# A change to a kernel

A Trainium2 kernel in Tile for eight cores. Each change is traced through the code before it is run; then its result is given, and at the end why.

## The inputs

From the reference program:

~~~python
kernel_name = 'mk_seq_preln_d1_jaxref_r2_464dff'
~~~

The reference program's inputs, by name, type and shape, before any split over the cores:

~~~text
L0_attn_x: bfloat16 [8, 1024, 512]
L0_attn_Wd_q_w: bfloat16 [512, 256]
L0_attn_Wd_q_b: bfloat16 [256]
L0_attn_Wu_q_w: bfloat16 [256, 512]
L0_attn_Wu_q_b: bfloat16 [512]
L0_attn_Wq_r_w: bfloat16 [256, 512]
L0_attn_Wq_r_b: bfloat16 [512]
L0_attn_Wk_r_w: bfloat16 [512, 512]
L0_attn_Wk_r_b: bfloat16 [512]
L0_attn_Wd_kv_w: bfloat16 [512, 256]
L0_attn_Wd_kv_b: bfloat16 [256]
L0_attn_Wu_k_w: bfloat16 [256, 512]
L0_attn_Wu_k_b: bfloat16 [512]
L0_attn_Wu_v_w: bfloat16 [256, 512]
L0_attn_Wu_v_b: bfloat16 [512]
L0_attn_Wo_w: bfloat16 [512, 512]
L0_attn_Wo_b: bfloat16 [512]
L0_ffn_W_r: bfloat16 [512, 512]
L0_ffn_W_k: bfloat16 [512, 512]
L0_ffn_W_v: bfloat16 [512, 512]
L0_ffn_mu_r: bfloat16 [512]
L0_ffn_mu_k: bfloat16 [512]
~~~

## The kernel

This version passes the check below.

~~~python
import numpy as np
from concourse import mybir
BF = mybir.dt.bfloat16
F16 = mybir.dt.float16
F32 = mybir.dt.float32
I32 = mybir.dt.int32
AF = mybir.ActivationFunctionType
OP = mybir.AluOpType
AX = mybir.AxisListType
S, D, H, DH = 1024, 512, 16, 32
NT = S // 128
SCALE = float(1.0 / np.sqrt(528.0))
EPS = 1e-5
ALPHA = 3.6
SQRT_MAGIC = 0x1FBD1DF5
CHUNKS = [(0, 256), (256, 256), (512, 256), (768, 128), (896, 128)]
GROUPS = [1, 2, 3, 0]
PERIOD = 4
def input_shard_spec():
    return {"L0_attn_x": (("core_a", "core_b", "hbm"), None, None)}
def _tables():
    pos = np.arange(S, dtype=np.float32)[:, None]
    ids = np.arange(D // 2, dtype=np.float32)
    theta = (np.float32(10000.0) ** (-2.0 * ids) / (D // 2)).astype(np.float32)
    r = pos * theta[None, :]
    cos, sin = np.cos(r).astype(np.float32), np.sin(r).astype(np.float32)
    tab = np.zeros((128, S), np.float32)
    for i in range(16):
        tab[2 * i] = cos[:, i] - 1.0
        tab[2 * i + 1] = cos[:, i] - 1.0
        tab[32 + 2 * i] = -sin[:, i]
        tab[32 + 2 * i + 1] = sin[:, i]
    tab[64:] = tab[:64]
    fold = np.zeros((128, 2, 128), np.float32)
    for i in range(32):
        for k in range(2):
            fold[64 * k + i, k, i] = 1.0
            fold[64 * k + 32 + i, k, i] = 1.0
    ind = np.zeros((128, 128), np.float32)
    for p in range(128):
        b = (p // 32) ^ 1
        ind[p, 32 * b:32 * b + 32] = ALPHA * ALPHA
    return tab, fold, ind, np.eye(128, dtype=np.float32)
def kernel(tc, ins, outs):
    nc = tc.nc
    out = outs[0]
    I = lambda n: ins["L0_attn_" + n]
    npdt = lambda d: mybir.dt.np(d)
    tab, fold, ind, eye = _tables()
    tab_d = nc.inline_tensor(tab, name="rope_tab")
    fold_d = nc.inline_tensor(fold.astype(npdt(F16)), name="fold_tab")
    eyeh_d = nc.inline_tensor(eye.astype(npdt(F16)), name="eye_h")
    eyeb_d = nc.inline_tensor(eye.astype(npdt(BF)), name="eye_b")
    ind_d = nc.inline_tensor(ind, name="ind_tab")
    with (
        tc.sbuf_pool(name="const", bufs=1) as cp,
        tc.sbuf_pool(name="act", bufs=1) as ap,
        tc.sbuf_pool(name="work", bufs=2) as wp,
        tc.sbuf_pool(name="pexp", bufs=7) as pexp,
        tc.psum_pool(name="pss", bufs=2) as pss,
        tc.psum_pool(name="psa", bufs=2) as psa,
        tc.psum_pool(name="psx", bufs=2) as psx,
    ):
        x_sb = ap.tile([128, NT, D], BF, name="x_sb")
        xv = I("x")[0].rearrange("(t p) d -> p t d", p=128)
        def xload(t, n):
            nc.sync.dma_start(out=x_sb[:, t:t + n, :], in_=xv[:, t:t + n, :])
        def cload(shape, dt, src, name, eng=None):
            t = cp.tile(shape, dt, name=name)
            (eng or nc.sync).dma_start(out=t[:], in_=src)
            return t
        def wload(name, kt, n, eng=None):
            return cload([128, kt, n], BF, I(name).rearrange("(k p) n -> p k n", p=128), "w_" + name, eng)
        def bload(ap_, n, name, eng=None):
            return cload([128, n], BF, ap_.rearrange("(k p) -> p k", p=128), "b_" + name, eng)
        def tload(src, kt, name, eng):
            w = cp.tile([128, kt, 512], BF, name=name)
            for k in range(kt):
                eng.dma_start_transpose(w[:, k, :], src[:, k * 128:(k + 1) * 128])
            return w
        xload(0, 2)
        wdkvT = tload(I("Wd_kv_w"), 2, "wdkvT", nc.scalar)
        eyeh = cload([128, 128], F16, eyeh_d[:, :], "eyeh")
        wukv = cp.tile([128, 4, 512], BF, name="wukv")
        wuk, wuv = wukv[:, 0:2, :], wukv[:, 2:4, :]
        nc.scalar.dma_start(out=wuk, in_=I("Wu_k_w").rearrange("(k p) n -> p k n", p=128))
        xload(2, 2)
        eyeb = cload([128, 128], BF, eyeb_d[:, :], "eyeb")
        wkr = cp.tile([128, 4, 512], BF, name="wkr")
        nc.scalar.dma_start(out=wkr[:], in_=I("Wk_r_w").rearrange("(k p) n -> p k n", p=128))
        xload(4, 2)
        wdq = wload("Wd_q_w", 4, 256, nc.scalar)
        b_dq = bload(I("Wd_q_b"), 2, "dq", nc.scalar)
        xload(6, 2)
        wuqr = cp.tile([128, 4, 512], BF, name="wuqr")
        wuq, wqr = wuqr[:, 0:2, :], wuqr[:, 2:4, :]
        nc.sync.dma_start(out=wuq, in_=I("Wu_q_w").rearrange("(k p) n -> p k n", p=128))
        nc.sync.dma_start(out=wqr, in_=I("Wq_r_w").rearrange("(k p) n -> p k n", p=128))
        indt = cload([128, 128], F32, ind_d[:, :], "indt")
        b_uq = bload(I("Wu_q_b"), 4, "uq")
        b_qr = bload(I("Wq_r_b"), 4, "qr")
        wdkv = wload("Wd_kv_w", 4, 256)
        nc.sync.dma_start(out=wuv, in_=I("Wu_v_w").rearrange("(k p) n -> p k n", p=128))
        b_dkv = bload(I("Wd_kv_b"), 2, "dkv")
        b_uv = bload(I("Wu_v_b"), 4, "uv")
        b_o = cload([1, 512], BF, I("Wo_b")[None, :], "b_o")
        wo = wload("Wo_w", 4, 512)
        tabt = cload([128, S], F32, tab_d[:, :], "tabt")
        foldt = cload([128, 2, 128], F16, fold_d[:, :, :], "foldt")
        rbt = {}
        for nm in ("Wq_r_b", "Wk_r_b"):
            rbt[nm] = cload([1, 32], BF, I(nm)[0:32][None, :], "rbt" + nm)
        mu_r = bload(ins["L0_ffn_mu_r"], 4, "mur")
        mu_k = bload(ins["L0_ffn_mu_k"], 4, "muk")
        mhalf = cp.tile([128, 8], F32, name="mhalf")
        nc.gpsimd.memset(mhalf[:], -0.5)
        tiny = cp.tile([128, 8], F32, name="tiny")
        nc.gpsimd.memset(tiny[:], 0.0)
        nc.scalar.activation(tiny[:], tiny[:], AF.Exp)
        q_aug = ap.tile([128, 8, S], F16, name="q_aug")
        k_aug = ap.tile([128, 8, S], F16, name="k_aug")
        neg2 = float(np.array([-1.0, -1.0], np.float16).view(np.float32)[0])
        def aug_init(g, eng):
            for a in range(2):
                r0 = 64 * a + 32
                eng.memset(q_aug[r0:r0 + 32, 2 * g:2 * g + 2, :].bitcast(F32), 0.0)
                eng.memset(k_aug[r0:r0 + 32, 2 * g:2 * g + 2, :].bitcast(F32), neg2)
        onerow = cp.tile([1, 512], F16, name="onerow")
        v_aug = ap.tile([128, NT, H, 33], F16, name="v_aug")
        xnT = ap.tile([128, 4, S], F16, name="xnT", tag="ev0")
        xb = x_sb[:].bitcast(F16)
        xn2T = ap.tile([128, 4, 16 + S], F16, name="xn2T")
        rcall = ap.tile([128, 128], F32, name="rcall")
        wqS = cp.tile([128, 2, 512], F16, name="wqS")
        ctall = ap.tile([128, 4, S], F16, name="ctall", tag="ev1")
        ctq, ckv = ctall[:, 0:2, :], ctall[:, 2:4, :]
        wkE = cp.tile([128, 4, 512], F16, name="wkE")
        scn = [0]
        def scratch(shape=(128, 512), dt=F32):
            scn[0] += 1
            pool, tag = ((pss, "sc"), (psx, "px"), (psx, "px"), (pss, "sc"), (psx, "px"), (psa, "av"))[scn[0] % 5]
            return pool.tile(list(shape), dt, name="scr", tag=tag)
        GA = GROUPS[0]
        def fold(g, pre=False):
            p = (scratch() if pre else misc()).rearrange("p (c n) -> p c n", c=4)
            cs = slice(g * 128, g * 128 + 128)
            for c in range(4):
                for j in range(2):
                    nc.tensor.matmul(p[:, c, :], wdkvT[:, j, c * 128:(c + 1) * 128], wuk[:, j, cs], start=(j == 0), stop=False)
                nc.tensor.matmul(p[:, c, :], eyeb[:], wkr[:, c, cs], start=False, stop=True)
            if pre:
                nc.scalar.copy(wkE[:, :, cs], p[:])
            else:
                nc.vector.tensor_copy(wkE[:, :, cs], p[:])
        mv = ap.tile([128, NT, 2], F32, name="mv")
        ve1 = ap.tile([128, NT], F32, name="ve1")
        rs1 = ap.tile([128, NT], F32, name="rs1")
        def ln_stats(t, n):
            for u in range(t, t + n):
                st = wp.tile([128, 6], F32, name="st")
                nc.vector.bn_stats(st[:], x_sb[:, u, :])
                nc.vector.bn_aggr(mv[:, u, :], st[:])
            nc.vector.tensor_scalar_add(ve1[:, t:t + n], mv[:, t:t + n, 1], EPS)
            nc.gpsimd.tensor_tensor(rs1[:, t:t + n], ve1[:, t:t + n], mhalf[:, 0:n], op=OP.pow)
        xns = {}
        def ln_x(t):
            xn = wp.tile([128, D], F16, name="xn", bufs=4)
            nc.vector.tensor_scalar(xn[:], x_sb[:, t, :], mv[:, t, 0:1], rs1[:, t:t + 1], op0=OP.subtract, op1=OP.mult)
            xns[t] = xn
        def ln_t(t):
            xn = xns[t]
            pt = scratch((128, 4, 128), F16)
            for c in range(4):
                nc.tensor.transpose(pt[:, c, :], xn[:, c * 128:(c + 1) * 128], eyeh[:])
            nc.scalar.copy(xnT[:, :, t * 128:(t + 1) * 128], pt[:])
        bqv = cp.tile([128, 4], F32, name="bqv")
        bdt = cp.tile([128, 4], F32, name="bdt")
        bdf = {"q": bdt[:, 0:2], "kv": bdt[:, 2:4]}
        def bias_prep():
            for cs in (slice(GA * 128, GA * 128 + 128), slice(0, GA * 128), slice(GA * 128 + 128, 512)):
                if cs.stop > cs.start:
                    nc.gpsimd.tensor_tensor(wqS[:, :, cs], wuq[:, :, cs], wqr[:, :, cs], op=OP.add)
        kst_t, qst_t, ind_t, mean_t, rope_t = {}, {}, {}, {}, {}
        tailst = {"on": False, "n": 0}
        def misc(dt=F32):
            if tailst["on"]:
                tailst["n"] += 1
                if tailst["n"] % 2:
                    return pss.tile([128, 512], dt, name="pxs", tag="sc")
            return psx.tile([128, 512], dt, name="px", tag="px")
        def evac(o, p):
            if tailst["on"]:
                nc.scalar.copy(o, p)
            else:
                nc.vector.tensor_copy(o, p)
        def ct_unit(kind, m, half, new=misc, pre=False):
            w, dst, b = (wdq, ctq, b_dq) if kind == "q" else (wdkv, ckv, b_dkv)
            cols = slice(half * 512, (half + 1) * 512)
            p = new()
            for c in range(4):
                nc.tensor.matmul(p[:], w[:, c, m * 128:(m + 1) * 128], xnT[:, c, cols], start=(c == 0), stop=(c == 3))
            if pre and m == 0:
                nc.scalar.activation(dst[:, m, cols], p[:], AF.Identity, bias=bdf[kind][:, m:m + 1])
            else:
                nc.vector.tensor_scalar_add(dst[:, m, cols], p[:], bdf[kind][:, m:m + 1])
        def slots(dst, g, half):
            cols = slice(half * 512, (half + 1) * 512)
            return [dst[64 * (j % 2):64 * (j % 2) + 32, 2 * g + j // 2, cols] for j in range(4)]
        def k_unit(g, half, new=misc, pre=False):
            p = new()
            cols = slice(half * 512, (half + 1) * 512)
            extra = rope_t.get(half) if g == 0 else None
            for c in range(4):
                nc.tensor.matmul(p[:], wkE[:, c, g * 128:(g + 1) * 128], xnT[:, c, cols], start=(c == 0), stop=(c == 3 and extra is None))
            if extra is not None:
                nc.tensor.matmul(p[:], foldt[:, 1, :], extra[:], start=False, stop=True)
            if half == 0:
                st = wp.tile([128, 6], F32, name="kst")
                nc.vector.bn_stats(st[:], p[:])
                kmv = wp.tile([128, 3], F32, name="kmv", bufs=4)
                nc.vector.bn_aggr(kmv[:, 0:2], st[:])
                iv = wp.tile([128, 128], BF, name="iv", bufs=4)
                nc.vector.tensor_scalar(iv[:], indt[:], kmv[:, 1:2], None, op0=OP.mult)
                ind_t[g], mean_t[g] = iv, kmv
                nc.vector.tensor_scalar(kmv[:, 2:3], kmv[:, 0:1], -1.0, None, op0=OP.mult)
            kmv = mean_t[g]
            ks = wp.tile([128, 512], F16, name="ks")
            if pre:
                nc.scalar.activation(ks[:], p[:], AF.Identity, bias=kmv[:, 2:3])
            else:
                nc.vector.tensor_scalar(ks[:], p[:], kmv[:, 0:1], None, op0=OP.subtract)
            def put():
                for j, d in enumerate(slots(k_aug, g, half)):
                    if pre:
                        nc.vector.tensor_copy(d, ks[32 * j:32 * j + 32, :])
                    else:
                        nc.sync.dma_start(out=d, in_=ks[32 * j:32 * j + 32, :])
            if pre == "late":
                return put
            put()
        def q_unit(g, half, new=misc, pre=False):
            p = new()
            cols = slice(half * 512, (half + 1) * 512)
            extra = rope_t.get(half) if g == 0 else None
            for c in range(2):
                nc.tensor.matmul(p[:], wqS[:, c, g * 128:(g + 1) * 128], ctq[:, c, cols], start=(c == 0), stop=(c == 1 and extra is None))
            if extra is not None:
                nc.tensor.matmul(p[:], foldt[:, 0, :], extra[:], start=False, stop=True)
            sq = wp.tile([128, 512], BF, name="sq", bufs=2)
            qst_t[(g, half)] = sq
            qs = wp.tile([128, 512], F16, name="qs")
            if pre:
                nc.scalar.activation(qs[:], p[:], AF.Identity, bias=bqv[:, g:g + 1])
            else:
                nc.vector.tensor_scalar_add(qs[:], p[:], bqv[:, g:g + 1])
            nc.vector.tensor_tensor(sq[:], qs[:], qs[:], op=OP.mult)
            for j, d in enumerate(slots(q_aug, g, half)):
                if pre:
                    nc.vector.tensor_copy(d, qs[32 * j:32 * j + 32, :])
                else:
                    nc.sync.dma_start(out=d, in_=qs[32 * j:32 * j + 32, :])
        def m_unit(g, half, new=misc, pre=False, c0=0, c1=512):
            p = new()
            cs = slice(c0, c1)
            nc.tensor.matmul(p[:, cs], ind_t[g][:], qst_t[(g, half)][:, cs], start=True, stop=True)
            y = wp.tile([128, 512], I32, name="my", bufs=1)
            nc.vector.tensor_scalar(y[:, cs], p[:, cs].bitcast(I32), 1, None, op0=OP.logical_shift_right)
            nc.vector.tensor_scalar(y[:, cs], y[:, cs], float(SQRT_MAGIC), None, op0=OP.add)
            mr = wp.tile([128, 512], F16, name="mr", bufs=2)
            nc.vector.tensor_scalar(mr[:, cs], y[:, cs].bitcast(F32), 60000.0, None, op0=OP.min)
            cols = slice(half * 512 + c0, half * 512 + c1)
            for j in range(4):
                a, b = j % 2, 32 * (j ^ 1)
                d = q_aug[64 * a + 32:64 * a + 33, 2 * g + j // 2, cols]
                if not pre:
                    nc.sync.dma_start(out=d, in_=mr[b:b + 1, cs])
                elif j < 2 and c0 == 0:
                    nc.scalar.copy(d, mr[b:b + 1, cs])
                else:
                    nc.vector.tensor_copy(d, mr[b:b + 1, cs])
        def v_unit(g, half, new=misc):
            p = new()
            for i in range(4):
                t = 4 * half + i
                for c in range(2):
                    nc.tensor.matmul(p[:, i * 128:(i + 1) * 128], ckv[:, c, t * 128:(t + 1) * 128], wuv[:, c, g * 128:(g + 1) * 128],
                                     start=(c == 0), stop=(c == 1))
            nc.vector.tensor_copy(v_aug[:, 4 * half:4 * half + 4, 4 * g:4 * g + 4, 0:32], p.rearrange("p (i h d) -> p i h d", i=4, d=32))
        wrs, wT = {}, {}
        def rope_setup():
            wk0 = cp.tile([128, 4, 64], F16, name="wk0")
            wq0 = cp.tile([128, 2, 64], F16, name="wq0")
            br = cp.tile([1, 128], F16, name="br_all")
            def spread(dst, src, o):
                nc.gpsimd.tensor_copy(dst[:, :, o:o + 32], src)
                sv = src.rearrange("p k (i e) -> p k i e", e=2)
                dv = dst[:, :, o + 32:o + 64].rearrange("p k (i e) -> p k i e", e=2)
                nc.gpsimd.tensor_copy(dv[:, :, :, 0:1], sv[:, :, :, 1:2])
                nc.gpsimd.tensor_copy(dv[:, :, :, 1:2], sv[:, :, :, 0:1])
            spread(wq0, wqr[:, :, 0:32], 0)
            spread(wk0, wkr[:, :, 0:32], 0)
            brv = br[:].rearrange("p (k n) -> p k n", k=1)
            spread(brv, rbt["Wq_r_b"][:].rearrange("p (k n) -> p k n", k=1), 0)
            spread(brv, rbt["Wk_r_b"][:].rearrange("p (k n) -> p k n", k=1), 64)
            wrs.update(k0=wk0, q0=wq0, b=br)
        def rope_unit(half):
            cols = slice(half * 512, (half + 1) * 512)
            p = misc()
            nc.tensor.matmul(p[:], wrs["b"][:], onerow[:], start=True, stop=False, skip_group_check=True)
            for c in range(2):
                nc.tensor.matmul(p[0:64, :], wrs["q0"][:, c, :], ctq[:, c, cols], start=False, stop=(c == 1), skip_group_check=True)
            for c in range(4):
                nc.tensor.matmul(p[64:128, :], wrs["k0"][:, c, :], xnT[:, c, cols], start=False, stop=(c == 3), skip_group_check=True)
            d = wp.tile([128, 512], F16, name="rd", bufs=2)
            nc.vector.tensor_tensor(d[:], p[:], tabt[:, cols], op=OP.mult)
            rope_t[half] = d
        def bias_unit2():
            bvb = wp.tile([128, 4, 128], F16, name="bvb", bufs=1)
            nc.vector.tensor_copy(bvb[:], b_uv[:].rearrange("p (m o) -> p m o", o=1).broadcast_to([128, 4, 128]))
            bo16 = wp.tile([1, 512], F16, name="bo16", bufs=1)
            nc.vector.tensor_copy(bo16[:], b_o[:])
            return bvb, bo16
        def bias_unit3(bvb, bo16):
            p = misc()
            for m in range(4):
                nc.tensor.matmul(p[:], bvb[:, m, :], wo[:, m, :], start=(m == 0), stop=False)
            nc.tensor.matmul(p[:], onerow[:, 0:128], bo16[:], start=False, stop=True)
            bb = wp.tile([128, 512], F32, name="bb", bufs=1)
            nc.vector.tensor_copy(bb[:], p[:])
            for t in range(NT):
                nc.gpsimd.tensor_tensor(xb[:, t, :], x_sb[:, t, :], bb[:], op=OP.add)
        pts, avp, o_t = {}, {}, {}
        def qk(key):
            ci, g, ti = key
            q0, qn = CHUNKS[ci]
            kpt = 512 // qn
            kb, pj = kpt * (ti // 2), ti % 2
            sc = pss.tile([128, 2, 512], F32, name="sc", tag="sc")
            for ki in range(kpt):
                kt = kb + ki
                for a in range(2):
                    r = slice(64 * a, 64 * a + 64)
                    nc.tensor.matmul(sc[:, a, ki * qn:(ki + 1) * qn], k_aug[r, 2 * g + pj, kt * 128:(kt + 1) * 128],
                                     q_aug[r, 2 * g + pj, q0:q0 + qn], start=True, stop=True)
            pe = pexp.tile([128, 2, 512], BF, name="pe")
            nc.scalar.activation(pe[:], sc[:], AF.Exp, scale=SCALE)
            pts[key] = pe
        def av(key):
            ci, g, ti = key
            q0, qn = CHUNKS[ci]
            kpt, nt = 512 // qn, qn // 128
            kb, pj = kpt * (ti // 2), ti % 2
            if ti == 0:
                avp[(ci, g)] = psa.tile([128, nt, 4, 33], F32, name="av", tag="av")
            acc = avp[(ci, g)]
            pe = pts.pop(key)
            for ki in range(kpt):
                kt = kb + ki
                for a in range(2):
                    j = 2 * pj + a
                    for u in range(nt):
                        first = kt == 0 and ti == 0 and a == 0 and u == 0 and ki == 0
                        nc.tensor.matmul(acc[:, u, j, :], pe[:, a, ki * qn + u * 128:ki * qn + (u + 1) * 128], v_aug[:, kt, 4 * g + j, :],
                                         start=first, stop=(kt == NT - 1), skip_group_check=True)
            if ti == 2 * (NT // kpt) - 1:
                if ci not in o_t:
                    o_t[ci] = wp.tile([128, nt, D], F16, name="o_t", bufs=3)
                base = (q0 // 128) * 16 + g * 4 * nt
                rc = rcall[:, base:base + 4 * nt].rearrange("p (u j) -> p u j", u=nt)
                nc.vector.reciprocal(rc, acc[:, :, :, 32])
                nc.vector.tensor_tensor(o_t[ci][:, :, g * 128:(g + 1) * 128].rearrange("p u (j d) -> p u j d", d=32), acc[:, :, :, 0:32],
                                        rc.rearrange("p u (j o) -> p u j o", o=1).broadcast_to([128, nt, 4, 32]), op=OP.mult)
                return (ci, g)
            return None
        def post(ci, tail=False):
            q0, qn = CHUNKS[ci]
            nt = qn // 128
            t0 = q0 // 128
            stt = {}
            ot = o_t[ci]
            units = []
            def oT_unit(u):
                pt = misc(F16).rearrange("p (c q) -> p c q", c=4)
                for c in range(4):
                    nc.tensor.transpose(pt[:, c, :], ot[:, u, c * 128:(c + 1) * 128], eyeh[:])
                o = wp.tile([128, 4, 128], F16, name="oT", bufs=3)
                evac(o[:], pt)
                stt[("oT", u)] = o
            def wo_unit(u):
                p = misc()
                o = stt[("oT", u)]
                for c in range(4):
                    nc.tensor.matmul(p[:], o[:, c, :], wo[:, c, :], start=(c == 0), stop=(c == 3))
                x1 = wp.tile([128, D], F32, name="x1", bufs=4)
                nc.vector.tensor_tensor(x1[:], p[:], xb[:, t0 + u, :], op=OP.add)
                stt[("x1", u)] = x1
                st = wp.tile([128, 6], F32, name="st")
                nc.vector.bn_stats(st[:], x1[:])
                mv2 = wp.tile([128, 2], F32, name="mv2")
                nc.vector.bn_aggr(mv2[:], st[:])
                ve = wp.tile([128, 1], F32, name="ve2")
                nc.vector.tensor_scalar_add(ve[:], mv2[:, 1:2], EPS)
                rs = wp.tile([128, 1], F32, name="rs2")
                nc.gpsimd.tensor_tensor(rs[:], ve[:], mhalf[:, 0:1], op=OP.pow)
                stt[("ln", u)] = (mv2, rs)
            def xn_unit(u):
                mv2, rs = stt[("ln", u)]
                x1 = stt[("x1", u)]
                xn = wp.tile([128, D], F16, name="xn", bufs=4)
                nc.vector.tensor_scalar(xn[:], x1[:], mv2[:, 0:1], rs[:], op0=OP.subtract, op1=OP.mult)
                stt[("xn", u)] = xn
            def xT_unit(u):
                pt = misc(F16).rearrange("p (c q) -> p c q", c=4)
                xn = stt[("xn", u)]
                for c in range(4):
                    nc.tensor.transpose(pt[:, c, :], xn[:, c * 128:(c + 1) * 128], eyeh[:])
                evac(xn2T[:, :, 16 + (t0 + u) * 128:16 + (t0 + u + 1) * 128], pt)
                if u == nt - 1:
                    mix()
            def mix():
                xc = xn2T[:, :, 16 + q0:16 + q0 + qn]
                xp = xn2T[:, :, 15 + q0:15 + q0 + qn]
                dd = wp.tile([128, 4, qn], F16, name="dd", tag="dd", bufs=1)
                nc.vector.tensor_tensor(dd[:], xc, xp, op=OP.subtract)
                xk = wp.tile([128, 4, qn], F16, name="xk", tag="xk", bufs=1)
                for c in range(4):
                    nc.vector.scalar_tensor_tensor(xk[:, c, :], dd[:, c, :], mu_k[:, c:c + 1], xn2T[:, c, 15 + q0:15 + q0 + qn], op0=OP.mult, op1=OP.add)
                xr = wp.tile([128, 4, qn], F16, name="xr", tag="xr", bufs=1)
                for c in range(4):
                    nc.vector.scalar_tensor_tensor(xr[:, c, :], dd[:, c, :], mu_r[:, c:c + 1], xn2T[:, c, 15 + q0:15 + q0 + qn], op0=OP.mult, op1=OP.add)
                stt["xk"], stt["xr"] = xk, xr
                stt["ka"] = wp.tile([128, 4, qn], BF, name="ka", tag="ka", bufs=1)
            mper = 512 // qn
            def k_u(i):
                p = misc()
                for mi in range(mper):
                    m = i * mper + mi
                    for c in range(4):
                        nc.tensor.matmul(p[:, mi * qn:(mi + 1) * qn], wT["W_k"][:, c, m * 128:(m + 1) * 128], stt["xk"][:, c, :],
                                         start=(c == 0), stop=(c == 3))
                kr = wp.tile([128, 512], BF, name="kr")
                if tailst["on"]:
                    nc.scalar.activation(kr[:], p[:], AF.Relu)
                else:
                    nc.vector.tensor_scalar_max(kr[:], p[:], 0.0)
                eng = nc.vector if tailst["on"] else nc.gpsimd
                eng.tensor_tensor(stt["ka"][:, i * mper:(i + 1) * mper, :].rearrange("p m q -> p (m q)"), kr[:], kr[:], op=OP.mult)
            def r_u(u):
                p = misc()
                for c in range(4):
                    nc.tensor.matmul(p[:], stt["xr"][:, c, u * 128:(u + 1) * 128], wT["W_r"][:, c, :], start=(c == 0), stop=(c == 3))
                th = wp.tile([128, 512], BF, name="th", bufs=3)
                nc.scalar.activation(th[:], p[:], AF.Tanh, scale=0.5)
                stt[("th", u)] = th
            def v_u(u):
                p = misc()
                for c in range(4):
                    nc.tensor.matmul(p[:], stt["ka"][:, c, u * 128:(u + 1) * 128], wT["W_v"][:, c, :], start=(c == 0), stop=(c == 3))
                w_ = wp.tile([128, 512], F32, name="w_", bufs=1)
                nc.vector.scalar_tensor_tensor(w_[:], stt[("th", u)][:], 1.0, p[:], op0=OP.add, op1=OP.mult)
                mine = wp.tile([128, D], BF, name="mine", bufs=4)
                nc.vector.scalar_tensor_tensor(mine[:], w_[:], 0.5, stt[("x1", u)][:], op0=OP.mult, op1=OP.add)
                send(u, mine)
            def send(u, mine):
                every = ap.tile([128, 8, D], BF, name="every", tag="ev%d" % ((sent[0] + 2) % 3))
                sent[0] += 1
                dst = every[:]
                with tc.collective(replica_groups=[list(range(8))], shared_outs=[dst], sems=1) as cc:
                    (recv,) = cc.sems
                    inc = cc.remote_dma_broadcast_einops(dst, mine[:], remote_sem=recv, repeat="R p f -> S p R f")
                    cc.wait_inc(recv, inc, acquire=[dst])
                nc.sync.dma_start(out=out.rearrange("r (t p) d -> p r t d", p=128)[:, :, t0 + u, :], in_=every[:])
            for u in range(nt):
                units.append((2 if u == 0 else 0, lambda u=u: oT_unit(u)))
            for u in range(nt):
                units.append((1 if u == 0 else 0, lambda u=u: wo_unit(u)))
            for u in range(nt):
                units.append((2 if u == 0 else 0, lambda u=u: xn_unit(u), 0))
            for u in range(nt):
                units.append((1 if u == 0 else 0, lambda u=u: xT_unit(u)))
            for i in range(4 // mper):
                units.append((2 if i == 0 else 0, lambda i=i: k_u(i)))
            for u in range(nt):
                units.append((0, lambda u=u: r_u(u)))
            for u in range(nt):
                units.append((1 if u == 0 else 0, lambda u=u: v_u(u)))
            return units
        def first_group():
            g = GROUPS[0]
            aug_init(g, nc.gpsimd)
            nc.gpsimd.memset(v_aug[:, :, :, 32:33], 1.0)
            ln_stats(0, 2)
            ln_stats(2, 2)
            fold(g, True)
            ln_x(0)
            ln_x(1)
            ln_t(0)
            ln_t(1)
            ln_stats(4, 2)
            ln_x(2)
            ln_x(3)
            ln_t(2)
            ln_t(3)
            ln_stats(6, 2)
            for t in range(4, 8):
                ln_x(t)
            nc.vector.tensor_copy(bdf["q"], b_dq[:])
            nc.vector.tensor_add(bqv[:], b_uq[:], b_qr[:])
            bias_prep()
            put_k = k_unit(g, 0, scratch, "late")
            ct_unit("q", 0, 0, scratch, True)
            ct_unit("q", 1, 0, scratch, True)
            ln_t(4)
            ln_t(5)
            put_k()
            nc.vector.tensor_copy(bdf["kv"], b_dkv[:])
            q_unit(g, 0, scratch, True)
            ln_t(6)
            ln_t(7)
            m_unit(g, 0, scratch, True, 0, 256)
            ct_unit("kv", 0, 0, scratch, True)
            ct_unit("kv", 1, 0, scratch, True)
            nc.gpsimd.memset(onerow[:], 1.0)
            nc.gpsimd.memset(xn2T[:, :, 0:16], 0.0)
            for gg in GROUPS[1:]:
                aug_init(gg, nc.gpsimd)
            rope_setup()
        def ffn_load():
            for nm in ("W_k", "W_r", "W_v"):
                w = cp.tile([128, 4, 512], BF, name="wT_" + nm)
                for k in range(4):
                    nc.sync.dma_start_transpose(w[:, k, :], ins["L0_ffn_" + nm][:, k * 128:(k + 1) * 128])
                wT[nm] = w
        order = []
        for g in GROUPS:
            order += [(0, g), (1, g)]
        for ci in range(2, len(CHUNKS)):
            order += [(ci, g) for g in GROUPS]
        keys = []
        for ci, g in order:
            kpt = 512 // CHUNKS[ci][1]
            keys += [(ci, g, ti) for ti in range(2 * (NT // kpt))]
        queues, slot, sent = [], [0], [0]
        def chain(units):
            queues.append({"u": list(units), "ready": slot[0]})
        held = {}
        need = {}
        high, low = [], []
        def mark(key, q):
            need[key] = (q, len(q))
        high += [(0, lambda: v_unit(GA, 0))]
        mark(("av", 0, GA, 0), high)
        high += [(0, lambda: k_unit(GA, 1, misc, True))]
        mark((0, GA, 4), high)
        high += [(0, lambda: m_unit(GA, 0, misc, True, 256, 512))]
        mark((1, GA, 0), high)
        high += [(0, lambda m=m: ct_unit("kv", m, 1)) for m in range(2)]
        high += [(0, lambda: v_unit(GA, 1))]
        mark(("av", 0, GA, 4), high)
        for g in GROUPS[1:]:
            if g == 0:
                high += [(0, lambda m=m: ct_unit("q", m, 1)) for m in range(2)]
                high += [(0, lambda: rope_unit(0)), (0, lambda: rope_unit(1))]
            high += [(0, lambda g=g: fold(g)), (0, lambda g=g: q_unit(g, 0)), (0, lambda g=g: k_unit(g, 0)),
                     (0, lambda g=g: k_unit(g, 1)), (0, lambda g=g: m_unit(g, 0))]
            mark((0, g, 0), high)
            high += [(0, lambda g=g: v_unit(g, 0)), (0, lambda g=g: v_unit(g, 1))]
            mark(("av", 0, g, 0), high)
            if g == GROUPS[1]:
                high += [(0, lambda: held.update(b=bias_unit2()) or bias_unit3(*held["b"]))]
        ffn_load()
        for i, g in enumerate(GROUPS):
            low += [(0, lambda g=g: q_unit(g, 1))]
            if i > 0:
                low += [(1, lambda g=GROUPS[i - 1]: m_unit(g, 1))]
                mark((2, GROUPS[i - 1], 0), low)
        low += [(1, lambda: m_unit(GROUPS[-1], 1))]
        mark((2, GROUPS[-1], 0), low)
        total = {id(high): len(high), id(low): len(low)}
        def force(key):
            if key in need:
                q, n = need[key]
                u = queues[0 if q is high else 1]["u"]
                while total[id(q)] - len(u) < n:
                    u.pop(0)[1]()
        chain(high)
        chain(low)
        def run_filler():
            s = slot[0]
            for qd in queues:
                while qd["u"] and len(qd["u"][0]) == 3 and s >= qd["ready"] + qd["u"][0][0]:
                    qd["u"].pop(0)[1]()
                    qd["ready"] = s
                if qd["u"] and len(qd["u"][0]) == 2 and s >= qd["ready"] + qd["u"][0][0]:
                    qd["u"].pop(0)[1]()
                    qd["ready"] = s + 1
                    return True
            return False
        E = mybir.EngineType
        with tc.manual_schedule(engines={E.PE, E.Activation, E.DVE, E.Pool}):
            first_group()
            done = set()
            def av_batch(ks):
                for k in ks:
                    force(("av",) + k)
                    fin = av(k)
                    if fin:
                        done.add(fin)
                        ci = fin[0]
                        if all((ci, g) in done for g in GROUPS):
                            chain(post(ci))
            prev, pos, credit = [], 0, 0.0
            while pos < len(keys):
                cur = keys[pos:pos + 2]
                credit = min(credit + (2.0 if pos < 16 else 1.6), 2.0)
                pos += 2
                for k in cur:
                    force(k)
                    qk(k)
                slot[0] += 1
                if credit >= 1.0 and run_filler():
                    credit -= 1.0
                av_batch(prev)
                slot[0] += 1
                if credit >= 1.0 and run_filler():
                    credit -= 1.0
                prev = cur
            av_batch(prev)
            tailst["on"] = True
            while any(qd["u"] for qd in queues):
                slot[0] += 1
                run_filler()
~~~

## The check

Each version is built for the chip and then run in the instruction-level simulator with its race detector on. The run must end, and the outputs must be finite and agree with the reference within bounds. A version can fail by a data race, a semaphore race, a deadlock, NaN or inf, wrong values, a read of memory that it has not written, or a refusal by the build. The simulator fills memory that was never written with NaN and refuses most reads of bytes that still belong to an earlier tile. Tile gives a tile its slot at its first write; tiles of one tag take their slots in the order in which the code first writes them, while other ready work may be reordered; a deadlock over slots is found when the kernel is built.

## Change 1, to the kernel above

~~~diff
--- before.py
+++ after.py
@@ -15,7 +15,8 @@
 SQRT_MAGIC = 0x1FBD1DF5
 CHUNKS = [(0, 256), (256, 256), (512, 256), (768, 128), (896, 128)]
 GROUPS = [1, 2, 3, 0]
-PERIOD = 4
+FL = 16
+RC_MAX, RC_MIN = 1e30, 1e-33
 def input_shard_spec():
     return {"L0_attn_x": (("core_a", "core_b", "hbm"), None, None)}
 def _tables():
@@ -112,6 +113,8 @@
             rbt[nm] = cload([1, 32], BF, I(nm)[0:32][None, :], "rbt" + nm)
         mu_r = bload(ins["L0_ffn_mu_r"], 4, "mur")
         mu_k = bload(ins["L0_ffn_mu_k"], 4, "muk")
+        onecol = cp.tile([128, 1], BF, name="onecol")
+        nc.gpsimd.memset(onecol[:], 1.0)
         mhalf = cp.tile([128, 8], F32, name="mhalf")
         nc.gpsimd.memset(mhalf[:], -0.5)
         tiny = cp.tile([128, 8], F32, name="tiny")
@@ -372,6 +375,64 @@
                                         rc.rearrange("p u (j o) -> p u j o", o=1).broadcast_to([128, nt, 4, 32]), op=OP.mult)
                 return (ci, g)
             return None
+        def range_flag():
+            hi = wp.tile([128, 1], F32, name="hi", bufs=1)
+            nc.vector.reduce_max(hi[:], rcall[:], axis=AX.X)
+            lo = wp.tile([128, 1], F32, name="lo", bufs=1)
+            nc.vector.tensor_reduce(lo[:], rcall[:], axis=AX.X, op=OP.min)
+            ok = wp.tile([128, 1], F32, name="ok", bufs=1)
+            nc.vector.tensor_scalar(ok[:], hi[:], RC_MAX, None, op0=OP.is_le)
+            ok2 = wp.tile([128, 1], F32, name="ok2", bufs=1)
+            nc.vector.tensor_scalar(ok2[:], lo[:], RC_MIN, None, op0=OP.is_ge)
+            both = wp.tile([128, 1], F32, name="both", bufs=1)
+            nc.vector.tensor_tensor(both[:], ok[:], ok2[:], op=OP.mult)
+            fl = wp.tile([128, FL], BF, name="fl", bufs=1)
+            nc.vector.tensor_scalar(fl[:], both[:].broadcast_to([128, FL]), -1.0, 1.0, op0=OP.mult, op1=OP.add)
+            held["flag"] = fl
+        def read_flag():
+            ev = held["every"]
+            f = wp.tile([128, 1], F32, name="fred", bufs=1)
+            nc.vector.reduce_max(f[:], ev[:, :, D], axis=AX.X)
+            fb = wp.tile([128, 1], BF, name="fredb", bufs=1)
+            nc.vector.tensor_copy(fb[:], f[:])
+            p = misc()
+            nc.tensor.matmul(p[0:1, 0:1], fb[:], onecol[:], start=True, stop=True)
+            fi = wp.tile([1, 1], I32, name="fi", bufs=1)
+            nc.vector.tensor_copy(fi[:], p[0:1, 0:1])
+            return nc.values_load(fi[0:1, 0:1], min_val=0, max_val=128)
+        def true_max():
+            mx = wp.tile([128, NT, H], F32, name="mx", bufs=1)
+            for h in range(H):
+                g, j = h // 4, h % 4
+                r = slice(64 * (j % 2), 64 * (j % 2) + 32)
+                sl = 2 * g + j // 2
+                for t in range(NT):
+                    sc = pss.tile([128, 2, 512], F32, name="scm", tag="sc")
+                    for half in range(2):
+                        nc.tensor.matmul(sc[:, half, :], q_aug[r, sl, t * 128:(t + 1) * 128], k_aug[r, sl, half * 512:(half + 1) * 512],
+                                         start=True, stop=True)
+                    nc.vector.reduce_max(mx[:, t, h:h + 1], sc[:].rearrange("p a b -> p (a b)"), axis=AX.X)
+            mh = wp.tile([128, NT, H], F16, name="mh", bufs=1)
+            nc.vector.tensor_scalar(mh[:], mx[:], 60000.0, -60000.0, op0=OP.min, op1=OP.max)
+            mt = wp.tile([16, S], F16, name="mt", bufs=1)
+            for t in range(NT):
+                pt = misc(F16)
+                nc.tensor.transpose(pt[0:16, 0:128], mh[:, t, :], eyeh[:])
+                nc.vector.tensor_copy(mt[:, t * 128:(t + 1) * 128], pt[0:16, 0:128])
+            for h in range(H):
+                g, j = h // 4, h % 4
+                r0 = 64 * (j % 2) + 32
+                nc.sync.dma_start(out=q_aug[r0:r0 + 1, 2 * g + j // 2, :], in_=mt[h:h + 1, :])
+        def safe_path():
+            held["safe"] = True
+            true_max()
+            for ci in range(len(CHUNKS)):
+                for g in GROUPS:
+                    for k in [k for k in keys if k[:2] == (ci, g)]:
+                        qk(k)
+                        av(k)
+                for u in post(ci):
+                    u[1]()
         def post(ci, tail=False):
             q0, qn = CHUNKS[ci]
             nt = qn // 128
@@ -430,6 +491,8 @@
                     nc.vector.scalar_tensor_tensor(xr[:, c, :], dd[:, c, :], mu_r[:, c:c + 1], xn2T[:, c, 15 + q0:15 + q0 + qn], op0=OP.mult, op1=OP.add)
                 stt["xk"], stt["xr"] = xk, xr
                 stt["ka"] = wp.tile([128, 4, qn], BF, name="ka", tag="ka", bufs=1)
+                if flagged(nt - 1):
+                    range_flag()
             mper = 512 // qn
             def k_u(i):
                 p = misc()
@@ -458,18 +521,25 @@
                     nc.tensor.matmul(p[:], stt["ka"][:, c, u * 128:(u + 1) * 128], wT["W_v"][:, c, :], start=(c == 0), stop=(c == 3))
                 w_ = wp.tile([128, 512], F32, name="w_", bufs=1)
                 nc.vector.scalar_tensor_tensor(w_[:], stt[("th", u)][:], 1.0, p[:], op0=OP.add, op1=OP.mult)
-                mine = wp.tile([128, D], BF, name="mine", bufs=4)
-                nc.vector.scalar_tensor_tensor(mine[:], w_[:], 0.5, stt[("x1", u)][:], op0=OP.mult, op1=OP.add)
+                mine = wp.tile([128, D + FL], BF, name="mine", bufs=3)
+                nc.vector.scalar_tensor_tensor(mine[:, 0:D], w_[:], 0.5, stt[("x1", u)][:], op0=OP.mult, op1=OP.add)
+                if flagged(u):
+                    nc.vector.tensor_copy(mine[:, D:D + FL], held["flag"][:])
                 send(u, mine)
+            def flagged(u):
+                return not held.get("safe") and ci == len(CHUNKS) - 1 and u == nt - 1
             def send(u, mine):
-                every = ap.tile([128, 8, D], BF, name="every", tag="ev%d" % ((sent[0] + 2) % 3))
+                n = D + FL if flagged(u) else D
+                every = ap.tile([128, 8, n], BF, name="every", tag="ev%d" % ((sent[0] + 2) % 3))
                 sent[0] += 1
                 dst = every[:]
+                if flagged(u):
+                    held["every"] = every
                 with tc.collective(replica_groups=[list(range(8))], shared_outs=[dst], sems=1) as cc:
                     (recv,) = cc.sems
-                    inc = cc.remote_dma_broadcast_einops(dst, mine[:], remote_sem=recv, repeat="R p f -> S p R f")
+                    inc = cc.remote_dma_broadcast_einops(dst, mine[:, 0:n], remote_sem=recv, repeat="R p f -> S p R f")
                     cc.wait_inc(recv, inc, acquire=[dst])
-                nc.sync.dma_start(out=out.rearrange("r (t p) d -> p r t d", p=128)[:, :, t0 + u, :], in_=every[:])
+                nc.sync.dma_start(out=out.rearrange("r (t p) d -> p r t d", p=128)[:, :, t0 + u, :], in_=every[:, :, 0:D])
             for u in range(nt):
                 units.append((2 if u == 0 else 0, lambda u=u: oT_unit(u)))
             for u in range(nt):
@@ -630,3 +700,6 @@
             while any(qd["u"] for qd in queues):
                 slot[0] += 1
                 run_filler()
+        flag = read_flag()
+        with tc.If(flag != 0):
+            safe_path()
~~~

### Trace

1. The hunks in order.
   - `PERIOD` is dropped; `FL`, `RC_MAX` and `RC_MIN` are added.
   - `onecol` [128,1] BF is added in `const`, set to 1.0.
   - New functions: `range_flag` (reads `rcall`), `read_flag` (reads `held["every"]`, tag px, loads a register), `true_max` (tag sc, tiles mx/mh/mt, row 32 or 96 of `q_aug`), and `safe_path` (re-runs `qk`, `av` and `post` for all five chunks).
   - `mix` calls `range_flag` on the last chunk.
   - `mine` widens to 528 columns with bufs 4 to 3; the flagged send moves 528 columns and `every` is [128,8,528] once.
   - After the manual schedule, `flag = read_flag()` and `with tc.If(flag != 0): safe_path()`.

2. Is `PERIOD` used anywhere? No printed line reads it, so its removal is inert.

3. Who writes `rcall` before `range_flag`? `base = (q0 // 128) * 16 + g * 4 * nt`. Chunk 0 covers 0..31, chunk 1 32..63, chunk 2 64..95, chunk 3 96..111 and chunk 4 112..127. All 128 columns are written by `nc.vector.reciprocal` before `post(4)` is chained, and `range_flag` runs in the last `xT_unit` of that post. The read is covered.

4. Is `fl` written before use? `mix` for ci=4 sets `held["flag"]`, and its `v_u(0)` comes later in the same unit list. With nt=1, `flagged(0)` is true for both. The columns `mine[:, 512:528]` are written only there, and unflagged sends take `mine[:, 0:n]` with n=512, so no unwritten column leaves. The value is 1 minus `both`, so 0 for ordinary data.

5. Is `read_flag` legal? `reduce_max` over `ev[:, :, 512]` gives [128,1]; a BF copy feeds a matmul with K=128, M=1, N=1 into PSUM, evacuated by VectorE to I32. Stationary `fb` and moving `onecol` are both BF. The largest sum is 128, matching `max_val=128`. The flag travels through the broadcast, so all cores hold the same eight flags and branch alike.

6. Space, in bytes per partition with 32-byte padding.
   - `const`: 50144, plus 32 for `onecol`, gives 50176.
   - `act`: 82944, plus 256 for the wider `every` (8448 against 8192), gives 83200.
   - `work`: 58816, minus 928 (`mine` 4×1024 to 3×1056), plus 288 for nine small tiles, plus mx 512, mh 256, mt 2048, gives 60992.
   - `pexp`: 14336.
   - The total is 208704. The Trainium skill puts usable space at about 208 KiB, so about 4,100 bytes remain. PSUM tags are unchanged: `scm` uses tag sc with the same 4 KiB shape.

7. Does `true_max` fit its engines? Matmuls use 32 rows at partitions 0 or 64 for both operands, with N=512 per bank. The VectorE max reads the PSUM pair. `mh` transposes [128,16] to [16,128] in F16, and `mt` is filled before the DMA rows to partitions 32 or 96. The `q_aug` rows written are the rows `m_unit` used; the later `qk` reads are of the same tile and get dependencies. Nothing stands open.

8. Which Python state does `safe_path` inherit? `pts` is filled by `qk` and popped by `av`. `avp[(ci, g)]` is replaced at `ti == 0`. `stt` is fresh in each `post`. What of `o_t`? The lines in `av` are:
   `if ci not in o_t:`
   `    o_t[ci] = wp.tile([128, nt, D], F16, name="o_t", bufs=3)`
   The main path has already put keys 0..4 into `o_t`, and no printed line clears it. `held["safe"] = True` governs only `flagged`. So in `safe_path` the test is false for every ci, and `av` writes `o_t[ci][:, :, g * 128:(g + 1) * 128]` into the main path's tile. `post(ci)` likewise takes `ot = o_t[ci]` and its transposes read it.

9. What does that do to tag o_t, which has three slots and five tiles? Trace the first writes.
   - Main path, chunk 0: `o_t[0]` takes slot 0. Chunk 1 takes slot 1, chunk 2 takes slot 2.
   - Chunk 3: `o_t[3]` is first written at (3, 1), last `ti`. All three slots are taken, so one of `o_t[0]`, `o_t[1]`, `o_t[2]` must be released.
   - A release comes after all accessors of the tile. Before this change the last accessor of `o_t[0]` was `oT_unit(1)` of `post(0)`, which is early. Now the last accessors of `o_t[0]`, `o_t[1]` and `o_t[2]` are writes and transposes inside `tc.If`.

10. Can the If block run before `o_t[3]` gets its slot? The condition comes from `values_load` of `fi`, which depends on `held["every"]`, the send of chunk 4. That needs `o_t[4]`, and `rcall` columns 112..127 written by `av` of chunk 4, behind chunk 3 in the scheduled engine order. The block is scheduled as one unit after that load. So `o_t[3]` waits for a release that follows the If, and the If waits for work after `o_t[3]`. The If being skipped at run time does not help, since accessors are counted when the kernel is built. The cycle is closed and independent of data.

11. Do other tags share the pattern? `held["every"]` is last read in `read_flag`, before the block's sends; `held["flag"]` is read once. `xb`, `rcall`, `q_aug`, `k_aug`, `v_aug`, `xn2T` and `wT` each have a slot of their own. `mine` at bufs 3 is always released after its send. Only `o_t` is caught.

12. Weighing: steps 2 to 7 close, and space fits with about 4 KiB spare. The reuse of five `o_t` tiles over three slots is certain on every schedule and is met while the kernel is built, before any value, race or unwritten read can arise. Less likely alternatives are a different builder refusal over the block, or a complaint about stale tile bytes. The forecast is a slot deadlock.

Verdict before the run: it deadlocks (chance of passing: 5 in 100).

### Result

The version deadlocked.

~~~text
concourse.bass_interp.DeadlockException: Deadlock detected!
Tile o_t_2748 (needed by I-2750, InstTensorTensor from kernel.py::374) is waiting for a slot of tag 'o_t' (without tag= or offset=, a tile's tag is its name) of pool 'work' (bufs=3); all of that tag's slots are held by o_t_2105, o_t_652, o_t_881.
If the tiles on a line above must be live at the same time, raise bufs= for their tag or give some of them another tag.
Core 0, ins I-2757, InstTensorTensor from kernel.py::456 deadlocked waiting for instruction I-2750, InstTensorTensor from kernel.py::374 to start in instruction I-2757
Core 0, ins I-2759, InstBNStats from kernel.py::459 deadlocked waiting for instruction I-2757, InstTensorTensor from kernel.py::456 to complete in instruction I-2759
Core 0, ins I-2761, InstBNStatsAggregate from kernel.py::461 deadlocked waiting for instruction I-2759, InstBNStats from kernel.py::459 to complete in instruction I-2761
Core 0, ins I-2763, InstTensorScalarPtr from kernel.py::463 deadlocked waiting for instruction I-2761, InstBNStatsAggregate from kernel.py::461 to complete in instruction I-2763
Core 0, ins I-2765, InstTensorTensor from kernel.py::465 deadlocked waiting for instruction I-2763, InstTensorScalarPtr from kernel.py::463 to complete in instruction I-2765
Core 0, ins I-2794, InstTensorTensor from kernel.py::456 deadlocked waiting for instruction I-2763, InstTensorScalarPtr from kernel.py::463 to start in instruction I-2794
Core 0, ins I-2794, InstTensorTensor from kernel.py::456 deadlocked waiting for instruction I-2757, InstTensorTensor from kernel.py::456 to start in instruction I-2794
Core 0, ins I-2796, InstBNStats from kernel.py::459 deadlocked waiting for instruction I-2794, InstTensorTensor from kernel.py::456 to complete in instruction I-2796
Core 0, ins I-2796, InstBNStats from kernel.py::459 deadlocked waiting for instruction I-2759, InstBNStats from kernel.py::459 to start in instruction I-2796
[cut]
~~~

## Trying a fix

Steps 8 to 10 found this fault: o_t_2748, needed by I-2750 at line 374, is the `o_t[3]` of step 9, and o_t_652, o_t_881 and o_t_2105 are chunks 0 to 2. The repair here gives `safe_path` tiles of its own, by emptying `o_t` first.

~~~diff
--- before.py
+++ after.py
@@ -426,4 +426,5 @@
         def safe_path():
             held["safe"] = True
+            o_t.clear()
             true_max()
             for ci in range(len(CHUNKS)):
~~~

With `o_t` empty, `av` makes a fresh tile per chunk inside the block, and the main path's tiles end with their own transposes, so three slots suffice again. No space is added: step 6's 208704 bytes stand. The dictionary is emptied after the fillers have run. The remaining risk is a second fault that the deadlock hid, in the register load or in the collectives inside `tc.If`; it weighs less than the cure. Chance of passing: 77 in 100.

The patched version passed the check.

The run confirms that the version with `o_t.clear()` builds, ends and agrees with the reference; it was not run on a chip. The patch cures the fault: the block no longer touches the main path's tiles, and it gives up no part of the change. The output prints no flag, so it does not show that the arm of `tc.If` was taken or that its arithmetic is right. For this fault the printed code shows no other place that still needs mending.

## Why change 1 failed

Tile releases a tile only after all its accessors, a stated rule of Tile, and an access traced inside `tc.If` counts whether or not the arm is taken at run time. In the kernel before the change `av` and `post` were traced once for each chunk, so the last accessor of each `o_t` tile was a transpose in that chunk's own `oT_unit`, and three slots served five tiles in turn. With the change, the last accessors of the first three tiles stand inside the block, whose condition needs the send of chunk 4, and that work comes after `o_t[3]`, which waits for one of their slots.

On a chip. The build stops while the instructions are being ordered, so no program exists and nothing reaches a chip.

The trace in hindsight. The forecast was right. Steps 8 to 10 decided it, and they hold: the uncleared dictionary, five tiles against three slots, and the cycle through the flag of chunk 4. Recounted, step 6 stands: 50176 + 83200 + 60992 + 14336 = 208704, with about 4,100 left of about 208 KiB; step 3's column ranges also stand. The pass of the patched version shows that the space and the operands build, and that no other tag deadlocks, as step 11 said. It does not show that the arithmetic of `true_max` in step 7 is right.

To carry over. When a change re-runs existing helpers in a later conditional block, check every Python dictionary that caches tiles between calls: a stale entry makes the block an accessor of the old tile and holds its slot past the work on which the block's condition depends. That deadlocks where this work needs the held slot for a new tile; a tile with a slot of its own, such as those in `wT`, may be read in the block without harm.
